# A change to a kernel

A Trainium2 kernel in raw Bass. Each change is traced through the code before it is run; then its result is given, and at the end why.

## The inputs

From the reference program:

~~~python
kernel_name = 'mk_adaln_d1_jaxref_r4_4f21b8'
~~~

The reference program's inputs, by name, type and shape:

~~~text
L0_attn_x: float32 [4, 1024, 256]
L0_attn_ln_gamma: float32 [256]
L0_attn_ln_beta: float32 [256]
L0_attn_q_gamma: float32 [64]
L0_attn_k_gamma: float32 [64]
L0_attn_w_q: float32 [256, 256]
L0_attn_w_k: float32 [256, 256]
L0_attn_w_v: float32 [256, 256]
L0_attn_w_o: float32 [256, 256]
L0_attn_b_o: float32 [256]
L0_ffn_wqkv: float32 [2, 256, 1536]
L0_ffn_q_scale: float32 [2, 64]
L0_ffn_k_scale: float32 [2, 64]
L0_ffn_wo: float32 [2, 512, 256]
L0_ffn_ln_g: float32 [2, 256]
L0_ffn_ln_b: float32 [2, 256]
L0_ffn_w1: float32 [2, 256, 1364]
L0_ffn_b1: float32 [2, 1364]
L0_ffn_w2: float32 [2, 682, 256]
L0_ffn_b2: float32 [2, 256]
L0_c: float32 [4, 256]
L0_wmod: float32 [256, 1536]
~~~

## The kernel

This version passes the check below. Parts that the changes do not touch are left out, as marked.

~~~python
from contextlib import ExitStack
import numpy as np
import concourse.bass as bass
from concourse import mybir
F32 = mybir.dt.float32
F32R = mybir.dt.float32r
U32 = mybir.dt.uint32
I32 = mybir.dt.int32
ALU = mybir.AluOpType
ACT = mybir.ActivationFunctionType
AX = mybir.AxisListType.X
P = 128
B, N, D = 4, 1024, 256
NT = N // P
KC = D // P
GH, HD = 4, 64
# ... lines 17 to 21 left out
LH = 8
INNER = LH * HD
PAIRS = LH // 2
HID = D * 4 * 2 // 3
NL = 2
NC = -(-HID // P)
CS = [HID // NC + (j < HID % NC) for j in range(NC)]
CO = [sum(CS[:j]) for j in range(NC)]
# ... lines 30 to 33 left out
QUAD = 4
GROUPS = NL * B * NT // QUAD
GL = GROUPS // NL
UNITS = GROUPS * QUAD
UL = UNITS // NL
ROUNDS = QUAD * PAIRS
HC = 2 * NC
# ... lines 41 to 44 left out
    def __init__(self, eng, sem, per_turn=0):
        self.eng, self.sem, self.per_turn, self.turn, self.n = eng, sem, per_turn, 0, 0
# ... lines 47 to 62 left out
def setup_block(nc, io, scratch, w, cols):
    with ExitStack() as ctx:
# ... lines 65 to 82 left out
        loaded = sem("loaded")
# ... lines 84 to 100 left out
        def _(sp):
            with nc.allow_non_contiguous_dma(reason="1024 words of c, transposed"):
                for k in range(KC):
                    sp.dma_start(c_t[:, k, :], io["c"].rearrange("b (k p) -> k p b", k=KC)[k]).then_inc(loaded, 16)
            sp.dma_start(wmod[:, :, :], io["wmod"].rearrange("(k p) n -> p k n", k=KC)).then_inc(loaded, 16)
            for i, name in enumerate(("wq", "wk", "wv", "wo")):
                sp.dma_start(raw[:, i, :, :], io[name].rearrange("(o p) n -> p o n", o=KC)).then_inc(loaded_w, 16)
            sp.dma_start(w["ident"][:, :], io["ident"]).then_inc(loaded_w, 16)
            for i, name in enumerate(("q_gamma", "k_gamma")):
                with nc.allow_non_contiguous_dma(reason="feature columns of the gains of q and k"):
                    for e in range(2):
                        sp.dma_start(w["g"][HD * e:HD * e + HD, i:i + 1], io[name].rearrange("(p a) -> p a", a=1)).then_inc(loaded_w, 16)
            sp.dma_start(w["bo"][:, :], io["bo"].unsqueeze(0).to_broadcast([P, D])).then_inc(loaded_w, 16)
            with nc.allow_non_contiguous_dma(reason="feature columns of the layer norm's gain and bias"):
                for i, name in enumerate(("ln_gamma", "ln_beta")):
                    sp.dma_start(w["ln"][:, i, :], io[name].rearrange("(k p) -> p k", k=KC)).then_inc(loaded_w, 16)
            sp.wait_ge(const_set, 2)
            for i, name in enumerate(("lg", "lb")):
                sp.dma_start(par[4 * i:4 * i + 4, :], io[name].rearrange("l (k p) -> (l k) p", k=KC)).then_inc(loaded_p, 16)
            for i in range(4):
                r, row = 8 + NC * i, io["b1"].rearrange("l (g n) -> (l g) n", g=2)[i]
                sp.dma_start(par[r:r + NF, 0:CS[0]], row[0:CO[NF]].rearrange("(c p) -> c p", c=NF)).then_inc(loaded_p, 16)
                sp.dma_start(par[r + NF:r + NC, 0:CS[-1]], row[CO[NF]:HID].rearrange("(c p) -> c p", c=NC - NF)).then_inc(loaded_p, 16)
            for l in range(2):
                sp.dma_start(raw1[:, l, :, :], io["w1"][l].rearrange("(k p) n -> p k n", k=KC)).then_inc(loaded_1, 16)
# ... lines 126 to 133 left out
        def _(act):
            act.wait_ge(loaded, 48)
            act.activation(c_exp[:, :, :], c_t[:, :, :], ACT.Exp, scale=-1.0).then_inc(exp_done, 1)
# ... lines 137 to 169 left out
        def _(dve):
# ... lines 171 to 173 left out
            dve.wait_ge(loaded, 48)
# ... lines 175 to 219 left out
        self.eng, self.level = eng, {}
    def wait_ge(self, sem, n):
        if self.level.get(id(sem), 0) < n:
            self.level[id(sem)] = n
            self.eng.wait_ge(sem, n)
# ... lines 225 to 248 left out
def attention_block(nc, io, scratch, w):
    with ExitStack() as ctx:
# ... lines 251 to 402 left out
        def _(eng):
# ... lines 404 to 453 left out
            def project(kind, i, ps):
                if kind == "xt":
                    n, k = divmod(i, KC)
                    t.wait_ge(xn_ready, 4 * n + 4)
                    for a in range(4):
                        last = eng.transpose(ps[:, P * a:P * a + P], x[:, n % 3, a, P * k:P * k + P], ident[:, :])
                elif kind == "qk":
                    n, a = divmod(i, 4)
                    t.wait_ge(xlo_ready, 2 * n + 2)
                    c = slice(P * a, P * a + P)
                    last = split3(eng, ps, [(x_hi[:, k, c], x_lo[:, k, c]) for k in range(KC)],
                                  [(hi[:, k, 0:A_QW], lo[:, k, 0:A_QW]) for k in range(KC)])
                elif kind == "v":
                    for e in range(2):
                        c = slice(P * (2 * (i % 2) + e), P * (2 * (i % 2) + e) + P)
                        last = split3(eng, ps[:, D * e:D * e + D], [(x_hi[:, k, c], x_lo[:, k, c]) for k in range(KC)],
                                      [(hi[:, k, A_QW:A_QW + D], lo[:, k, A_QW:A_QW + D]) for k in range(KC)])
                elif kind == "qt":
                    h, m = divmod(i, 4)
                    t.wait_ge(qn_ready, 4 * h + 4)
                    c = (D if m % 2 == 0 else 0) + P * (m // 2)
                    for a in range(4):
                        last = eng.transpose(ps[:, P * a:P * a + P], qk[:, (4 * h + a) % 8, c:c + P], ident[:, :])
                elif kind == "mx":
                    t.wait_ge(mxp_ready, i + 1)
                    last = eng.transpose(ps[:, 0:P], mxp[:, i % 2, :], ident[:, :])
                else:
                    b, a = i // 4, i % 4 // 2
                    t.wait_ge(y_ready, 4 * b + 3 + a)
                    for e in range(2):
                        c = slice(P * (2 * (i % 2) + e), P * (2 * (i % 2) + e) + P)
                        last = split3(eng, ps[:, D * e:D * e + D], [(y_hi[:, 2 * p + a, c], y_lo[:, 2 * p + a, c]) for p in range(2)],
                                      [(hi[:, p, 3 * D:4 * D], lo[:, p, 3 * D:4 * D]) for p in range(2)])
                last.then_inc(done[kind], 1)
# ... lines 488 to 505 left out
        def _(eng):
# ... lines 507 to 519 left out
            def evict(kind, i):
# ... lines 521 to 523 left out
                if kind == "xt":
# ... lines 525 to 527 left out
                    eng.activation(x_hi[:, k, :], ps, ACT.Identity, scale=ln[:, 0, k:k + 1], bias=ln[:, 1, k:k + 1]).then_inc(xhi_ready, 1)
# ... lines 529 to 541 left out
                elif kind == "v":
                    n, a = divmod(i, 2)
                    if n >= A_VR:
                        b, e = divmod(n - A_VR, 2)
                        t.wait_ge(pv_done, NT * (4 * b + 3) + 4 * e + 4)
                    eng.copy(v[:, n % A_VR, 2 * a:2 * a + 2, :], ps.rearrange("p (a d) -> p a d", a=2)).then_inc(v_ready, 1)
                else:
# ... lines 549 to 552 left out
                    else:
                        eng.activation(qt_place(i)[0], ps, ACT.Identity, scale=g[:, 2:3]).then_inc(th_ready, 1)
            def apply(c, col, what, ready):
                t.wait_ge(chain_ready, chains(c))
                eng.activation(what, what, ACT.Identity, scale=cr[:, c % 2, col:col + 1], bias=nmr[:, c % 2, col:col + 1]).then_inc(ready, 1)
            for n, j, R in ticks():
# ... lines 559 to 563 left out
                if at == NT - 1 and 0 <= U < A_UNITS:
                    t.wait_ge(pv_done, NT * (U + 1))
# ... lines 566 to 588 left out
        def _(eng):
# ... lines 590 to 596 left out
            eng.tensor_copy(one_r[:, :].rearrange("p (a d) -> p a d", a=2), one[:, :].unsqueeze(1).to_broadcast([P, 2, HD])).then_inc(preset, 1)
# ... lines 598 to 633 left out
            def evict(kind, i):
# ... lines 635 to 652 left out
                elif kind == "mx":
                    if i >= 2:
                        t.wait_ge(done["s"], NT * (i - 1))
                    eng.tensor_tensor(mrow[:, i % 2, :].rearrange("p (t n) -> p t n", t=4), ps[:, 0:P].unsqueeze(1).to_broadcast([P, 4, P]),
                                      blk[:, :, :], ALU.mult).then_inc(m_ready, 1)
                else:
# ... lines 659 to 661 left out
                    eng.tensor_tensor(ps, ps, ga[:, b % 2, :].unsqueeze(1).to_broadcast([P, 2, D]), ALU.mult).then_inc(t_ready, 1)
# ... lines 663 to 686 left out
            for n, j, R in ticks():
# ... lines 688 to 701 left out
                if j in (6, 7, 8, 9) and 0 <= n < A_HALVES:
# ... lines 703 to 705 left out
                    eng.tensor_reduce(ss[:, j - 6, :], scr[:, u % 2, :].rearrange("p (g d) -> p g d", d=HD), AX, ALU.add).then_inc(scr_used, 1)
# ... lines 707 to 721 left out
                if n == A_HALVES + 5 and j in (3, 7):
# ... lines 723 to 728 left out
                    eng.tensor_tensor(what, what, m3[:, 0, :].unsqueeze(1).to_broadcast([P, 2, D]), ALU.add).then_inc(h0v_ready, 1)
# ... lines 730 to 732 left out
        def _(eng):
# ... lines 734 to 736 left out
            for n, j, R in ticks():
# ... lines 738 to 774 left out
                if odd == 0 and 0 <= b < B and j in (2, 3, 5, 7):
                    i = 4 * b + (2, 3, 5, 7).index(j)
                    if not h0_last(i):
# ... lines 778 to 782 left out
                        eng.tensor_tensor(what, what, m3[:, 0, :].unsqueeze(1).to_broadcast([P, 2, D]), ALU.add).then_inc(h0_ready, 1)
        @block.sync
        def _(eng):
# ... lines 786 to 788 left out
            def load_x(h):
                if h >= 3:
                    t.wait_ge(done["xt"], 2 * (h - 3) + 2)
                eng.dma_start(x[:, h % 3, :, :], tokens(io["x"], h // 2, A_QW * (h % 2), 4)).then_inc(x_loaded[h % 3], 16)
            def load_rows(what, b, first, count, loaded):
                eng.dma_start(what, scratch["mod"][b:b + 1, D * first:D * (first + count)].to_broadcast([P, D * count])).then_inc(loaded, 16)
# ... lines 795 to 799 left out
            for n, j, R in ticks():
# ... lines 801 to 812 left out
                if odd == 0 and 0 <= b < B:
# ... lines 814 to 817 left out
                    if j in (2, 3, 11, 14):
# ... lines 819 to 823 left out
                        eng.dma_start(xr[:, i % 2, :, :], tokens(io["x"], b, 2 * P * (i % 4), 2)).then_inc(xr_loaded[i % 2], 16)
                if b == B - 1 and odd == 0 and j == 4:
                    t.wait_ge(done["xt"], 2 * (2 * B - 3) + 2)
                    for i in range(4 * B - 2, 4 * B):
                        eng.dma_start(xr_at(i), tokens(io["x"], b, 2 * P * (i % 4), 2)).then_inc(xe_loaded, 16)
# ... lines 829 to 851 left out
        before = self.holder.get(bank)
# ... lines 853 to 862 left out
def layers_block(nc, io, scratch, out, ident, cols):
    with ExitStack() as ctx:
# ... lines 865 to 871 left out
        w2 = [sb(f"w2_{s}", [P, NC, D], F32R) for s in ("hi", "lo")]
        scales = sb("scales", [P, 4, HD])
        tab = sb("tab", [P, NT, 4, HD])
# ... lines 875 to 881 left out
        t1 = sb("t1", [P, 2, 2 * LH, HD])
# ... lines 883 to 924 left out
        tab_ready = sem("tab_ready")
        wq_loaded, wo_loaded, w1_loaded, w2_loaded = (sem(f"{n}_loaded") for n in ("wq", "wo", "w1", "w2"))
        wq_hi, wo_hi, w1_hi, w2_hi = (sem(f"{n}_split") for n in ("wq", "wo", "w1", "w2"))
        wq_ready, wo_ready, w1_ready, w2_ready = (sem(f"{n}_ready") for n in ("wq", "wo", "w1", "w2"))
        piece_loaded = sem("piece_loaded")
# ... lines 930 to 990 left out
        AT_2 = [pt[:, i, :, :].rearrange("p c n -> p (c n)") for i in range(2)] + pieces[3:4]
# ... lines 992 to 994 left out
        def _(eng):
# ... lines 996 to 1002 left out
            def qkv(n, a):
# ... lines 1004 to 1006 left out
                w.wait_ge(wq_ready, KC if n < UL else KC + 2 * 3)
# ... lines 1008 to 1010 left out
            def qk_transpose(n):
                rows = t1[:, n % 2, :, :].rearrange("p h d -> p (h d)")
                for kind, c in (("q_t", 0), ("k_t", INNER)):
                    ps = fill(w, kind, n, "T")
                    w.wait_ge(rot_ready, n + 1)
                    for j in range(PAIRS):
                        last = eng.transpose(ps[:, P * j:P * j + P], rows[:, c + P * j:c + P * j + P], ident[:, :])
                    last.then_inc(done[kind][0], 1)
            def scores(n, c):
# ... lines 1020 to 1023 left out
                for e in range(2):
                    rows = slice(HD * e, HD * e + HD)
# ... lines 1026 to 1037 left out
            def values(n, c):
# ... lines 1039 to 1043 left out
                for e in range(2):
                    q = HD * (2 * c + e)
                    for v, s in enumerate(slots_of(n)):
                        last = eng.matmul(banks["O"][HD * e:HD * e + HD, P * c:P * c + P], vt[:, s, q:q + HD], pt[:, R % 2, 2 * e + v, :],
                                          start=(v == 0), stop=(v == windows(n) - 1))
                last.then_inc(pv_done, 1)
            def project(n):
                ps = fill(w, "wo", n, "T")
                w.wait_ge(o_ready, n + 1)
                w.wait_ge(wo_ready, 1 if n < UL else 3)
                split3(eng, ps[:, 0:D], [(o_hi[:, n % 2, c, :], o_lo[:, n % 2, c, :]) for c in range(PAIRS)],
                       [(wo[0][:, c, :], wo[1][:, c, :]) for c in range(PAIRS)]).then_inc(done["wo"][0], 1)
# ... lines 1056 to 1061 left out
            def hidden(m):
                q, j = divmod(m, NC)
                for kind, a, e in (("g", HID, 0), ("a", 0, 1)):
                    ps = fill(w, kind, m, f"A{2 * (m % 2) + e}")
                    w.wait_ge(f_ready, 2 * q + 2)
                    w.wait_ge(w1_ready, KC if m < HC * GL else KC + 6)
                    c = slice(CO[j] + a, CO[j] + a + CS[j])
                    split3(eng, ps[0:CS[j], 0:2 * P], [(w1[0][:, k, c], w1[1][:, k, c]) for k in range(KC)],
                           [(f_hi[:, q % 2, k, :], f_lo[:, q % 2, k, :]) for k in range(KC)]).then_inc(done[kind][0], 1)
            def outputs(m):
                q, j = divmod(m, NC)
# ... lines 1073 to 1079 stand in the diff
                    c = slice(P * i, P * i + P)
                    eng.matmul(ps, u_hi[0:n, s, c], w2[0][0:n, j, :], start=(j == 0 and i == 0), stop=False, skip_group_check=True)
                    eng.matmul(ps, u_hi[0:n, s, c], w2[1][0:n, j, :], start=False, stop=False, skip_group_check=True)
                    last = eng.matmul(ps, u_lo[0:n, s, c], w2[0][0:n, j, :], start=False, stop=(j == NC - 1), skip_group_check=True)
                last.then_inc(w2_done, 1)
            h_transpose(0), h_transpose(1)
            for g in range(-1, GROUPS + 1):
                first, following, m0 = QUAD * g, QUAD * (g + 1), HC * g
                if g == GROUPS:
                    for j in range(NC):
                        outputs(HC * (g - 1) + NC + j)
                    break
                if g >= 0:
                    for r in range(0, EARLY, 2):
                        if r >= 4:
                            p_transpose(*head(first, r - 4)), p_transpose(*head(first, r - 3))
                        scores(*head(first, r)), scores(*head(first, r + 1))
# ... lines 1097 to 1106 stand in the diff
                            values(*head(first, r - 4)), values(*head(first, r - 3))
                for k in range(SLOTS):
                    ahead = following < UNITS
                    r = EARLY + 2 * k
                    if g >= 0 and k < 4:
                        p_transpose(*head(first, r - 4)), p_transpose(*head(first, r - 3))
                    if g >= 0 and k < 2:
                        scores(*head(first, r)), scores(*head(first, r + 1))
# ... lines 1115 to 1122 stand in the diff
                            h_transpose(following + 1)
                        if k < 4:
                            values(*head(first, r - 4)), values(*head(first, r - 3))
                    if k in (4, 7) and ahead:
                        h_transpose(following + 1 + k // 3)
# ... lines 1128 to 1131 left out
                    if k in (10, 11) and ahead:
                        qk_transpose(following + k - 10)
# ... lines 1134 to 1136 left out
        def _(eng):
# ... lines 1138 to 1166 left out
            def exps(n, c):
# ... lines 1168 to 1170 left out
                for e in range(2):
                    w.wait_ge(sm_ready, 2 * R + e + 1)
                    row = sm[:, R % SS, e, 0:P * windows(n)]
                    eng.activation(row, row, ACT.Exp, bias=nb[:, R % SS, e:e + 1], scale=-1.0,
                                   accum_out=rsum[:, R % SS, e:e + 1]).then_inc(ex_ready, 1)
            def pt_out(n, c):
# ... lines 1177 to 1179 left out
                if n >= QUAD * (GL + 1):
                    w.wait_ge(w2_ready, 2 + 3)
# ... lines 1182 to 1196 left out
            def gelu(m):
# ... lines 1198 to 1201 left out
                if m >= HC * (GL - 1):
                    w.wait_ge(wq_ready, KC + 6)
                if m >= HC * GL:
                    w.wait_ge(w1_ready, KC + 6)
                c = 8 + 2 * NC * (m // (HC * GL)) + NC + j
                eng.activation(ge[0:CS[j], m % 2, :], ps[0:CS[j], 0:2 * P], ACT.Gelu, bias=cols[0:CS[j], c:c + 1]).then_inc(ge_ready, 1)
            def u_split(m):
# ... lines 1209 to 1212 left out
                eng.copy(u_hi[0:CS[j], m % US, :], up[0:CS[j], m % 3, :]).then_inc(uhi_ready, 1)
# ... lines 1214 to 1217 left out
            def first_w2_wo():
                w.wait_ge(w2_loaded, 32)
                eng.copy(w2[0][0:CS[0], 0:NF, :], raw_2[0:CS[0], 0:NF, :]).then_inc(w2_hi, 1)
                eng.copy(w2[0][0:CS[-1], NF:NC, :], raw_2[0:CS[-1], NF:NC, :]).then_inc(w2_hi, 1)
                w.wait_ge(wo_loaded, 16)
                eng.copy(wo[0][:, :, :].rearrange("p c n -> p (c n)"), raw_o).then_inc(wo_hi, 1)
            def first_w1():
                w.wait_ge(w1_loaded, 32)
                for k in range(KC):
                    eng.activation(w1[0][:, k, :], raw_1[k][:, 0:2 * HID], ACT.Copy, scale=cols[:, k:k + 1]).then_inc(w1_hi, 1)
            def piece_q(i):
                w.wait_ge(piece_loaded, 16 * (4 if i < 4 else 6))
# ... lines 1230 to 1232 left out
            def piece_o(i):
                w.wait_ge(piece_loaded, 16 * 10)
                filled(w, "wo", UL - 1)
                eng.copy(wo[0][:, 2 * i:2 * i + 2, :].rearrange("p c n -> p (c n)"), AT_O[i]).then_inc(wo_hi, 1)
            def piece_1(i):
                w.wait_ge(piece_loaded, 16 * (10 if i < 2 else 14))
                filled(w, "a", HC * GL - 1)
                k, s = divmod(i, 3)
# ... lines 1241 to 1247 stand in the diff
            first_wqkv()
            h_out(0), h_out(1)
            for g in range(-1, GROUPS):
                first, following, m0 = QUAD * g, QUAD * (g + 1), HC * g
                ahead = following < UNITS
                if g >= 0:
                    for r in range(EARLY):
# ... lines 1255 to 1261 left out
                        if r == 10 and ahead:
                            h_out(following)
                        if g == GL - 1:
                            for i in W_Q.get(r, ()):
                                piece_q(i)
                        if g == GL:
# ... lines 1268 to 1271 left out
                for k in range(SLOTS):
# ... lines 1273 to 1278 left out
                    if k < HC and ahead:
                        qkv_out(following + k // 3, k % 3)
# ... lines 1281 to 1288 stand in the diff
                        h_out(following + 1 + k // 3)
                    if k in (2, 5, 10, 12) and ahead:
                        squares(following + k // 3 - k // 10)
# ... lines 1292 to 1297 left out
                    if k in (11, 12) and ahead:
                        qk_out(following + k - 11)
# ... lines 1300 to 1303 left out
                if g >= 0:
                    u_split(m0 + HC - 1)
        @block.vector
        def _(eng):
# ... lines 1308 to 1317 left out
            def norms(q, also=None):
                w.wait_ge(sq_used, 2 * q + 2)
                n = 4 * LH
                link.done(eng.tensor_scalar(ss[:, q % 2, 0:n], ss[:, q % 2, 0:n], NORM_EPS ** 2, None, ALU.max))
                if also is not None:
                    j = 2 * (also % 2)
                    link.done(eng.tensor_scalar(ss[:, q % 2, n:n + 2], mv[:, j:j + 2, 1], LN_EPS, None, ALU.add))
# ... lines 1325 to 1334 stand in the diff
            def minima(n, c):
                R = PAIRS * n + c
                filled(w, "s", R)
                w.wait_ge(par_loaded, 16 * 3)
                w.wait_ge(w2_ready, 2)
# ... lines 1340 to 1357 left out
            def residual(n):
                ps = filled(w, "wo", n)
                x = xs[:, n % XS, 0:3:2, :]
                eng.tensor_tensor(x, ps[:, 0:D].rearrange("p (c n) -> p c n", c=2), x, ALU.add).then_inc(x1_ready, 1)
# ... lines 1362 to 1366 left out
            def deviation(q):
                j = 2 * (q % 2)
                link(eng.tensor_scalar(var[:, :], mv[:, j:j + 2, 1], LN_EPS, None, ALU.add))
# ... lines 1370 to 1376 stand in the diff
                    if n >= 2:
                        filled(w, "x_t", n - 2)
                    eng.tensor_scalar(xn[:, n % 2, :].rearrange("p (c n) -> p c n", c=2), xs[:, n % XS, 0:2, :],
                                      mv[:, n % QUAD, 0:1], scale[:, n % 2:n % 2 + 1], ALU.subtract, ALU.mult).then_inc(xn_ready, 1)
# ... lines 1381 to 1385 left out
            def up_out(m):
# ... lines 1387 to 1389 left out
                if m >= HC * (GL - 1):
                    w.wait_ge(wq_ready, KC + 6)
                if m >= HC * GL:
# ... lines 1393 to 1395 left out
                c = 8 + 2 * NC * (m // (HC * GL)) + j
                eng.scalar_tensor_tensor(out=up[0:CS[j], m % 3, :], in0=ps[0:CS[j], 0:2 * P], scalar=cols[0:CS[j], c:c + 1],
                                         in1=ge[0:CS[j], m % 2, :], op0=ALU.add, op1=ALU.mult).then_inc(up_ready, 1)
            def u_split(m):
                j = m % NC
                w.wait_ge(uhi_ready, m + 1)
                eng.tensor_tensor(u_lo[0:CS[j], m % US, :], up[0:CS[j], m % 3, :], u_hi[0:CS[j], m % US, :].bitcast(F32),
                                  ALU.subtract).then_inc(u_ready, 1)
            def y_out(q):
                ps = filled(w, "y", q)
                w.wait_ge(xb_ready, 2 * q + 2)
                y = yb[:, 2 * (q % 2):2 * (q % 2) + 2, :].rearrange("p a d -> p (a d)")
                eng.tensor_tensor(y, ps[:, :], y, ALU.add).then_inc(y_ready, 1)
            def first_wqkv():
                for k in range(KC):
                    w.wait_ge(wq_hi, k + 1)
                    eng.tensor_tensor(wqkv[1][:, k, :], raw_q[:, k, :], wqkv[0][:, k, :].bitcast(F32), ALU.subtract).then_inc(wq_ready, 1)
# ... lines 1413 to 1425 left out
            for g in range(-1, GROUPS + 1):
                first, following, m0 = QUAD * g, QUAD * (g + 1), HC * g
                ahead = following < UNITS
                if g == GROUPS:
                    u_split(m0 - 1)
                    y_out(2 * g - 2), y_out(2 * g - 1)
                    break
                if g >= 0:
# ... lines 1434 to 1441 stand in the diff
                        if r == 0 and g >= 1:
# ... lines 1443 to 1452 stand in the diff
                            h_split(following)
                        if g == GL:
                            for i in W_1.get(r - 1, ()):
                                piece_1(i)
                for k in range(SLOTS):
                    r = EARLY + 2 * k
                    if k in (5, 8) and ahead:
                        h_split(following + 2 + (k - 5) // 3)
                    if g >= 0:
# ... lines 1462 to 1467 left out
                        if k == 0:
                            residual(first + 1)
                            if ahead:
                                h_split(following + 1)
# ... lines 1472 to 1479 left out
                        if k == 4:
                            residual(first + 2)
                    if k >= 5 and g >= 0:
                        up_out(m0 + k - 5)
                    if k >= 6 and g >= 0:
# ... lines 1485 to 1493 stand in the diff
                                deviation(first // 2 + 1)
                                layer_norm(first // 2 + 1, rs)
                    if k == 7 and ahead:
                        norms(following // 2, also=first // 2 + 1 if g >= 0 else None)
                        if g >= 0:
                            layer_norm(first // 2 + 1, rn[:, (following // 2) % 2, 4 * LH:4 * LH + 2])
                    if k == 9 and g >= 0:
                        f_split(first + 2), f_split(first + 3)
# ... lines 1502 to 1508 stand in the diff
                    up_out(m0 + HC - 1)
                    u_split(m0 + HC - 2)
# ... lines 1511 to 1520 stand in the diff
                H2 = HD // 2
# ... lines 1522 to 1528 stand in the diff
                    eng.tensor_tensor(dst[:, :, :, lo:lo + H2], src[:, :, :, hi:hi + H2],
                                      table[:, :, 1, lo:lo + H2].unsqueeze(2).to_broadcast([P, 2, LH, H2]),
# ... lines 1531 to 1533 left out
                eng.tensor_tensor(t1[:, n % 2].rearrange("p (a h) d -> p a h d", a=2), src,
                                  table[:, :, 0, :].unsqueeze(2).to_broadcast([P, 2, LH, HD]), ALU.mult).then_inc(trig_ready, 1)
            def probabilities(n, c):
# ... lines 1537 to 1539 left out
                eng.tensor_tensor(row, row, rinv[:, R % SS, :].unsqueeze(2).to_broadcast([P, 2, P * windows(n)]), ALU.mult).then_inc(pn_ready, 1)
# ... lines 1541 to 1546 left out
            def finish(n):
# ... lines 1548 to 1551 left out
                w.wait_ge(gate_loaded, 16 * (i // NT + 1))
# ... lines 1553 to 1556 left out
            def first_w2_wo():
                w.wait_ge(w2_hi, 2)
                eng.tensor_tensor(w2[1][0:CS[0], 0:NF, :], raw_2[0:CS[0], 0:NF, :], w2[0][0:CS[0], 0:NF, :].bitcast(F32),
                                  ALU.subtract).then_inc(w2_ready, 1)
                eng.tensor_tensor(w2[1][0:CS[-1], NF:NC, :], raw_2[0:CS[-1], NF:NC, :], w2[0][0:CS[-1], NF:NC, :].bitcast(F32),
                                  ALU.subtract).then_inc(w2_ready, 1)
# ... lines 1563 to 1565 left out
            def piece_q(i):
# ... lines 1567 to 1569 left out
                eng.tensor_tensor(wqkv[1][:, k, c], AT_Q[i], wqkv[0][:, k, c].bitcast(F32), ALU.subtract).then_inc(wq_ready, 1)
# ... lines 1571 to 1573 left out
                                  wo[0][:, 2 * i:2 * i + 2, :].rearrange("p c n -> p (c n)").bitcast(F32), ALU.subtract).then_inc(wo_ready, 1)
            def piece_2(i):
                w.wait_ge(w2_hi, 2 + i + 1)
# ... lines 1577 to 1583 stand in the diff
                if g == GROUPS:
                    for n in range(first - QUAD, first):
                        finish(n)
                    break
                if g >= 0:
                    for r in range(EARLY):
                        if r >= 2 and r % 2 == 0:
                            probabilities(*head(first, r - 2)), probabilities(*head(first, r - 1))
                        if r in (2, 6) and g >= 1:
# ... lines 1593 to 1598 stand in the diff
                        if g == GL:
                            for i in W_O.get(r, ()):
                                piece_o(i)
                for k in range(SLOTS):
# ... lines 1603 to 1614 stand in the diff
                        first_w2_wo()
        @block.sync
        def _(eng):
            w = Once(eng)
            def load(n):
# ... lines 1620 to 1629 left out
                src = scratch["x"][l, b]
                eng.dma_start(xs[:, s, 0:3:2, :], src[t * P + 1:t * P + P + 1, :].rearrange("p (c n) -> p c n", c=2)).then_inc(xs_loaded[s], 16)
                eng.dma_start(xs[:, s, 1, :], src[t * P:t * P + P, P:D]).then_inc(xs_loaded[s], 16)
# ... lines 1633 to 1643 left out
            def load_base(n):
# ... lines 1645 to 1650 left out
                else:
                    w.wait_ge(w2_ready, 2 + 3)
                if t == 0:
                    if b:
                        w.wait_ge(gy_ready, i)
                    eng.dma_start(gate[:, :], scratch["gate"][b:b + 1, :].to_broadcast([P, D])).then_inc(gate_loaded, 16)
                eng.dma_start(base[:, n % 2, :], scratch["base"][b, t * P:t * P + P, :]).then_inc(base_loaded[n % 2], 16)
            def store(n):
                l, b, t = place(n)
                if l == 0:
                    w.wait_ge(y_ready, n // 2 + 1)
                    dst = scratch["x"][1, b, t * P + 1:t * P + P + 1, :]
                else:
# ... lines 1664 to 1671 stand in the diff
                    eng.dma_start(scales[:, 2 * i + 1, 0:HD // 2], row[:, HD // 2:HD].to_broadcast([P, HD // 2])).then_inc(tab_loaded, 16)
                    eng.dma_start(scales[:, 2 * i + 1, HD // 2:HD], row[:, 0:HD // 2].to_broadcast([P, HD // 2])).then_inc(tab_loaded, 16)
            def take(dst, src):
                eng.dma_start(dst, src).then_inc(piece_loaded, 16)
            def take_q():
                w.wait_ge(u_ready, HC * (GL - 1))
                filled(w, "x_t", UL - QUAD - 1)
                for i in range(6):
                    if i == 4:
                        w.wait_ge(wq_ready, KC + 2)
                    k, s = divmod(i, 3)
                    take(AT_Q[i], io["wqkv"][1, P * k:P * k + P, 512 * s:512 * s + 512])
            def take_1(i):
                k, s = divmod(i, 3)
                take(AT_1[i][:, 0:W1C[s].stop - W1C[s].start], io["w1"][1, P * k:P * k + P, W1C[s]])
            def take_rest():
                w.wait_ge(u_ready, HC * GL)
                filled(w, "x_t", UL - 1)
                w.wait_ge(wq_ready, KC + 6)
                for i in range(2):
                    take(AT_O[i].rearrange("p (c n) -> p c n", c=2), io["f_wo"][1, 2 * P * i:2 * P * i + 2 * P, :].rearrange("(c p) n -> p c n", c=2))
                take_1(0), take_1(1)
                w.wait_ge(wo_ready, 3)
# ... lines 1695 to 1711 stand in the diff
            eng.dma_start(raw_o.rearrange("p (c n) -> p c n", c=PAIRS), io["f_wo"][0].rearrange("(c p) n -> p c n", c=PAIRS)).then_inc(wo_loaded, 16)
            for k in range(KC):
                eng.dma_start(raw_1[k][:, 0:2 * HID], io["w1"][0, P * k:P * k + P, :]).then_inc(w1_loaded, 16)
            eng.dma_start(mask[:, :, :], io["mask"]).then_inc(par_loaded, 16)
            for l in range(NL):
                eng.dma_start(b2[:, l, :], io["b2"][l:l + 1, :].to_broadcast([P, D])).then_inc(par_loaded, 16)
            for g in range(GROUPS):
                first, following = QUAD * g, QUAD * (g + 1)
                ahead = following < UNITS
                def quarter(i):
                    if ahead:
                        load(following + i)
                if g == 0:
                    top(0)
                quarter(0)
# ... lines 1727 to 1746 stand in the diff
            store(UNITS - 2), store(UNITS - 1)
            for j in range(QUAD):
                w.wait_ge(y_stored[j], 16 * GROUPS)
def constants():
    f32 = np.float32
    half = np.arange(0, HD, 2, dtype=f32)
    pos = np.arange(N, dtype=f32)
    freqs = pos[:, None] * (f32(1.0) / f32(10000.0) ** (half / f32(HD)))
    xbase = (half + f32(0.4 * HD)) / f32(1.4 * HD)
    scale = xbase[None, :] ** ((pos[:, None] - N // 2) / f32(P // 2))
    cos, sin = np.cos(freqs), np.sin(freqs)
    tabs = [np.concatenate(t, axis=-1) for f in (scale, 1.0 / scale)
            for t in ((cos * f, cos * f), (-sin * f, sin * f))]
    tabs[0], tabs[1] = -QK_SCALE * tabs[0], -QK_SCALE * tabs[1]
    rope = np.stack(tabs, axis=1).reshape(NT, P, 4, HD)
    q, k = np.arange(P)[:, None], np.arange(P)[None, :]
    own = np.where(k <= q, 0.0, BIG)
    before = np.where(k >= q, 0.0, BIG)
# ... lines 1765 to 1767 left out
def build(nc, io, out, kind="Internal"):
    def dram(name, shape):
        return nc.dram_tensor(name, shape, F32, kind=kind).ap() if kind != "Internal" else nc.dram_tensor(name, shape, F32).ap()
# ... lines 1771 to 1776 left out
    with ExitStack() as ctx:
# ... lines 1778 to 1781 left out
        with ExitStack() as inner:
# ... lines 1783 to 1786 left out
            setup_block(nc, io, scratch, w, cols)
            attention_block(nc, io, scratch, w)
        layers_block(nc, io, scratch, out, ident, cols)
_INS = {"x": "L0_attn_x", "ln_gamma": "L0_attn_ln_gamma", "ln_beta": "L0_attn_ln_beta", "q_gamma": "L0_attn_q_gamma",
# ... lines 1791 to 1793 left out
        "w1": "L0_ffn_w1", "b1": "L0_ffn_b1", "w2": "L0_ffn_w2", "b2": "L0_ffn_b2", "c": "L0_c", "wmod": "L0_wmod"}
def kernel(**inputs):
# ... lines 1796 to 1800 left out
    io = {k[3:]: nc.dram_tensor(k, a.shape, mybir.dt.from_np(a.dtype), kind="ExternalInput").ap() for k, a in arrays.items()}
# ... lines 1802 to 1805 left out
~~~

## The check

Each version is built for the chip and then run in the instruction-level simulator with its race detector on. The run must end, and the outputs must be finite and agree with the reference within bounds. A version can fail by a data race, a semaphore race, a deadlock, NaN or inf, wrong values, a read of memory that it has not written, or a refusal by the build. The simulator fills memory that was never written with NaN and refuses most reads of bytes that still belong to an earlier tile.

## Change 1, to the kernel above

~~~diff
--- before.py
+++ after.py
@@ -1073,7 +1073,7 @@
                 if j == 0:
                     fill(w, "y", q, "OP"[q % 2])
                 w.wait_ge(u_ready, m + 1)
-                w.wait_ge(w2_ready, 2 if m < HC * GL else 2 + 3)
+                w.wait_ge(w2_ready, 2 if m < HC * GL else 2 + min(j // 2 + 1 + 3 * (q - 2 * GL), 3))
                 n, s = CS[j], m % US
                 for i in range(2):
                     ps = banks["OP"[q % 2]][:, D * i:D * i + D]
@@ -1097,10 +1097,10 @@
                         if g >= 1:
                             for j in OUT_AT.get(r, ()):
                                 outputs(HC * (g - 1) + NC + j)
+                        if r in (6, 8):
+                            qk_transpose(first + 2 + (r - 6) // 2)
                         if r == 8:
                             project(first)
-                        if r in (6, 8):
-                            qk_transpose(first + 2 + (r - 6) // 2)
                         if r == 10 and following < UNITS:
                             h_transpose(following)
                         if r >= 4:
@@ -1115,8 +1115,8 @@
                     if k < HC and ahead:
                         qkv(following + k // 3, k % 3)
                     if g >= 0:
-                        if k in (0, 4, 6):
-                            project(first + (1, 0, 2, 3)[k // 2])
+                        if k in (0, 4, 5):
+                            project(first + max(1, k - 2))
                         if k == 3:
                             x_transpose(first), x_transpose(first + 1)
                         if k == 0 and ahead:
@@ -1241,7 +1241,7 @@
                 n = W1C[s].stop - W1C[s].start
                 eng.activation(w1[0][:, k, W1C[s]], AT_1[i][:, 0:n], ACT.Copy, scale=cols[:, 2 + k:3 + k]).then_inc(w1_hi, 1)
             def piece_2(i):
-                w.wait_ge(piece_loaded, 16 * 17)
+                w.wait_ge(piece_loaded, 16 * (15 if i == 0 else 17))
                 filled(w, "y", 2 * GL - 1)
                 n = CS[2 * i]
                 eng.copy(w2[0][0:n, 2 * i:2 * i + 2, :].rearrange("p c n -> p (c n)"), AT_2[i][0:n, :]).then_inc(w2_hi, 1)
@@ -1281,8 +1281,8 @@
                     if g >= 0:
                         if k < 2:
                             exps(*head(first, r)), exps(*head(first, r + 1))
-                        if g == GL and k in (6, 7, 8):
-                            piece_2(k - 6)
+                        if g == GL and k in (7, 9, 11):
+                            piece_2((k - 7) // 2)
                         if k == 3:
                             f_out(first), f_out(first + 1)
                     if (k in (4, 7) or k == 0 and g >= 0) and ahead:
@@ -1325,10 +1325,12 @@
                     n += 2
                 link.wait()
                 rsqrt(eng, link, rn[:, q % 2, 0:n], ss[:, q % 2, 0:n], ra[:, 0:n])
-            def rotated(n):
+            def added(n):
                 w.wait_ge(trig_ready, 3 * n + 3)
                 a = t1[:, n % 2]
                 eng.tensor_tensor(a, a, t2[:, n % 2], ALU.add).then_inc(t2_used, 1)
+            def rotated(n):
+                a = t1[:, n % 2]
                 w.wait_ge(t2_used, n + 1)
                 eng.tensor_tensor(a, a, rn[:, (n // 2) % 2, 2 * LH * (n % 2):2 * LH * (n % 2) + 2 * LH].unsqueeze(2).to_broadcast([P, 2 * LH, HD]),
                                   ALU.mult).then_inc(rot_ready, 1)
@@ -1370,7 +1372,7 @@
                 rsqrt(eng, link, rs[:, :], var[:, :], tmp[:, :])
             def layer_norm(q, scale):
                 if q >= (UL - QUAD) // 2:
-                    w.wait_ge(wq_ready, KC + 6)
+                    w.wait_ge(wq_ready, KC + 3)
                 if q >= UL // 2:
                     w.wait_ge(w1_ready, KC + 6)
                 for n in (2 * q, 2 * q + 1):
@@ -1434,8 +1436,6 @@
                     for r in range(EARLY):
                         if r == 8:
                             o_split(first)
-                        if r == 4 and g >= 1:
-                            y_out(2 * g - 1)
                         if r >= 2 and r % 2 == 0:
                             inverse(*head(first, r - 2)), inverse(*head(first, r - 1))
                         minima(*head(first, r))
@@ -1443,10 +1443,12 @@
                             u_split(m0 - 1)
                         if r == 1 and g >= 1:
                             y_out(2 * g - 2)
-                        if r == 3:
-                            norms(first // 2 + 1)
-                        if r in (5, 7):
-                            rotated(first + 2 + (r - 5) // 2)
+                        if r in (3, 6):
+                            added(first + 1 + r // 3)
+                        if r in (4, 7):
+                            rotated(first + 1 + r // 3)
+                        if r == 5 and g >= 1:
+                            y_out(2 * g - 1)
                         if r == 9:
                             residual(first)
                         if r == 11 and ahead:
@@ -1485,9 +1487,9 @@
                         u_split(m0 + k - 6)
                     if g >= 0:
                         if k == 5:
+                            residual(first + 3)
+                        if k == 6:
                             moments(first + 2)
-                        if k == 6:
-                            residual(first + 3)
                         if k == 7:
                             moments(first + 3)
                             if not ahead:
@@ -1502,7 +1504,10 @@
                     if k in (3, 6, 11, 13) and ahead:
                         sums(following + k // 3 - 1)
                     if k in (8, 9) and ahead:
+                        added(following + k - 8)
                         rotated(following + k - 8)
+                    if k == 14 and ahead:
+                        norms(following // 2 + 1)
                     if g == -1 and k == 7:
                         first_w1()
                 if g >= 0:
@@ -1511,10 +1516,10 @@
         @block.gpsimd
         def _(eng):
             w = Once(eng)
-            def tables(l):
+            def tables(l, i):
+                part = tab[:, NT // 4 * i:NT // 4 * i + NT // 4, :, :].rearrange("p t c d -> p t (c d)")
                 w.wait_ge(tab_loaded, 16 * 7 * (l + 1))
-                eng.tensor_tensor(tab[:, :, :, :].rearrange("p t c d -> p t (c d)"), tab[:, :, :, :].rearrange("p t c d -> p t (c d)"),
-                                  scales[:, :, :].rearrange("p c d -> p (c d)").unsqueeze(1).to_broadcast([P, NT, 4 * HD]),
+                eng.tensor_tensor(part, part, scales[:, :, :].rearrange("p c d -> p (c d)").unsqueeze(1).to_broadcast([P, NT // 4, 4 * HD]),
                                   ALU.mult).then_inc(tab_ready, 1)
             def trig(n):
                 l, b, t = place(n)
@@ -1522,7 +1527,7 @@
                 src = qk[:, n % 3].rearrange("p (a h) d -> p a h d", a=2)
                 dst = t2[:, n % 2].rearrange("p (a h) d -> p a h d", a=2)
                 table = tab[:, t].rearrange("p (a s) d -> p a s d", a=2)
-                w.wait_ge(tab_ready, l + 1)
+                w.wait_ge(tab_ready, 4 * (l + 1))
                 w.wait_ge(qk_ready, 2 * n + 2)
                 w.wait_ge(sq_used, n + 1)
                 for lo, hi in ((0, H2), (H2, 0)):
@@ -1577,7 +1582,8 @@
                 n = CS[2 * i]
                 eng.tensor_tensor(w2[1][0:n, 2 * i:2 * i + 2, :].rearrange("p c n -> p (c n)"), AT_2[i][0:n, :],
                                   w2[0][0:n, 2 * i:2 * i + 2, :].rearrange("p c n -> p (c n)").bitcast(F32), ALU.subtract).then_inc(w2_ready, 1)
-            tables(0)
+            for i in range(4):
+                tables(0, i)
             for g in range(-1, GROUPS + 1):
                 first, following, m0 = QUAD * g, QUAD * (g + 1), HC * g
                 ahead = following < UNITS
@@ -1593,6 +1599,8 @@
                             finish(first - 4 + r // 3), finish(first - 3 + r // 3)
                         if r == 10:
                             x_bias(first)
+                        if g == GL - 1 and r in (8, 9, 10, 11):
+                            tables(1, r - 8)
                         if g == GL - 1:
                             for i in W_Q.get(r, ()):
                                 piece_q(i)
@@ -1603,12 +1611,10 @@
                     r = EARLY + 2 * k
                     if k < 3 and g >= 0:
                         probabilities(*head(first, r - 2)), probabilities(*head(first, r - 1))
-                    if g == GL and k in (6, 7, 8):
-                        piece_2(k - 6)
+                    if g == GL and k in (7, 9, 11):
+                        piece_2((k - 7) // 2)
                     if k in (1, 5, 7) and g >= 0:
                         x_bias(first + 1 + (k - 1) // 3)
-                    if g == GL - 1 and k == 3:
-                        tables(1)
                     if k in (4, 7, 12, 14) and ahead:
                         trig(following + {4: 0, 7: 1, 12: 2, 14: 3}[k])
                     if g == -1 and k == 5:
@@ -1664,8 +1670,9 @@
                     w.wait_ge(y2_ready, n - UL + 1)
                     dst = out[b, t * P:t * P + P, :]
                 eng.dma_start(dst, yb[:, n % QUAD, :]).then_inc(y_stored[n % QUAD], 16)
-            def tables(l):
+            def table(l):
                 eng.dma_start(tab[:, :, :, :].rearrange("p t c d -> p t (c d)"), io["rope"].rearrange("t p c d -> p t (c d)")).then_inc(tab_loaded, 16)
+            def scale(l):
                 for i, name in enumerate(("q_scale", "k_scale")):
                     row = io[name][l:l + 1, :]
                     eng.dma_start(scales[:, 2 * i, :], row.to_broadcast([P, HD])).then_inc(tab_loaded, 16)
@@ -1695,17 +1702,16 @@
                 w.wait_ge(w1_ready, KC + 2)
                 for i in range(2, 6):
                     take_1(i)
-            def take_2():
+            def take_2(i):
                 w.wait_ge(w1_ready, KC + 6)
                 w.wait_ge(pv_done, PAIRS * QUAD * (GL + 1))
-                for i in range(3):
-                    n = CS[2 * i]
-                    take(AT_2[i][0:n, :].rearrange("p (c n) -> p c n", c=2),
-                         io["w2"][1, CO[2 * i]:CO[2 * i] + 2 * n, :].rearrange("(c p) n -> p c n", c=2))
+                n = CS[2 * i]
+                take(AT_2[i][0:n, :].rearrange("p (c n) -> p c n", c=2),
+                     io["w2"][1, CO[2 * i]:CO[2 * i] + 2 * n, :].rearrange("(c p) n -> p c n", c=2))
             load(0), load(1)
             eng.dma_start(raw_q, io["wqkv"][0].rearrange("(k p) n -> p k n", k=KC)).then_inc(wq_loaded, 16)
             load(2), load(3)
-            tables(0)
+            table(0), scale(0)
             w2_v = io["w2"]
             eng.dma_start(raw_2[0:CS[0], 0:NF, :], w2_v[0, 0:CO[NF], :].rearrange("(c p) n -> p c n", c=NF)).then_inc(w2_loaded, 16)
             eng.dma_start(raw_2[0:CS[-1], NF:NC, :], w2_v[0, CO[NF]:HID, :].rearrange("(c p) n -> p c n", c=NC - NF)).then_inc(w2_loaded, 16)
@@ -1727,20 +1733,25 @@
                 if g == GL - 1:
                     take_q()
                     w.wait_ge(trig_ready, 3 * UL)
-                    tables(1)
+                    table(1)
                 if g == GL:
                     take_rest()
+                if g == 1:
+                    w.wait_ge(tab_ready, 4)
+                    scale(1)
                 if g >= 1:
                     store(first - 2), store(first - 1)
                 shift(first)
                 quarter(1)
                 shift(first + 1)
                 quarter(2)
-                if g == GL:
-                    take_2()
                 shift(first + 2)
                 quarter(3)
+                if g == GL:
+                    take_2(0)
                 shift(first + 3)
+                if g == GL:
+                    take_2(1), take_2(2)
                 load_base(first), load_base(first + 1)
                 store(first), store(first + 1)
                 load_base(first + 2), load_base(first + 3)
~~~

### Trace

1. Hunks in diff order.
- PE `outputs`: graded wait on `w2_ready`.
- PE: `qk_transpose` before `project` at r=8; the last `project` moves from k=6 to k=5 (bank "T").
- ACT `piece_2`: `piece_loaded` threshold 16*15 for i=0; slots k=7,9,11.
- DVE: `rotated` split into `added` and `rotated` (`t1`, `t2`, `rn`); `layer_norm` waits `wq_ready` KC+3; `y_out`, `norms`, `residual` and `moments` moved.
- Pool: `tables` in four parts (`tab_ready` to 4 per layer), layer 1's at g=GL-1, r=8..11; `piece_2` slots.
- SP: `tables` becomes `table` + `scale` (`tab_loaded`); `scale(1)` at g=1; `take_2(i)` split around `shift(first + 3)`.

2. Constants. GROUPS = 2*4*8/4 = 16, GL = 8, UNITS = 64, UL = 32. HID = 682, NC = 6, CS = [114,114,114,114,113,113], HC = 12, KC = 2. Rounds 12 to 15 fall at k<2, so EARLY = 12.

3. `outputs`. m=96 gives q=16. j=0,1 wait for 3, j=2,3 for 4, j=4,5 for 5. `piece_2(i)` writes `w2` columns 2i and 2i+1 on Pool after ACT's `w2_hi`, and Pool issues the pieces in order. For q=17, `min(j // 2 + 1 + 3, 3)` is 3. Each j finds its own piece finished, so the graded wait closes.

4. `project`. `max(1, k - 2)` gives 1, 2, 3 at k=0, 4, 5: every unit once. DVE takes `residual(first + 3)` at k=5 as well. Whether `o_split(first + 3)` stands before it on DVE lies in left-out lines; no finding. At r=8 the swap keeps `project(first)` before DVE's `residual(first)` at r=9.

5. DVE rotation. `added` runs at r=3,6 for units first+2 and first+3, `rotated` at r=4,7 for the same units; PE's transposes of them come at r=6,8. For following units, `added` then `rotated` run at k=8,9. `rotated` keeps `w.wait_ge(t2_used, n + 1)`, so its read of `t1` follows the add's completion even on one engine. The Trainium skill's VectorE page says that a same-engine read-after-write needs such a semaphore. Closed by that wait.

6. `norms(following // 2 + 1)` at k=14 needs `sq_used` for units following+2 and +3. Their `sums` run at k=11 and 13 on the same queue, after `squares` at 10 and 12. The `rn` slot q % 2 was last read by `rotated` two pairs earlier, at r=7 at the latest. The trip g=-1 makes `norms(1)`, which group 0 reads at r=4. Closed.

7. `layer_norm` with KC+3. Which piece shares `xn` is not printed in full. The reuse can be read partly: `take_q` waits KC+2 before pieces 4 and 5, so those two reuse the buffers of pieces 0 and 1; `gelu` and `up_out` still wait KC+6; `load_base` waits on `w2_ready`, which fits a piece lying in `base`. A threshold of three pieces fits `xn` as piece 2. The mapping itself is left out; no finding.

8. Tables. Layer 0: one table DMA and six scale DMAs make 112; four Pool parts bring `tab_ready` to 4. `scale(1)` at g=1 waits for 4, so all reads of the old scales are over and the wait for 112 has been passed. It adds 96, then `table(1)` at g=7 adds 16: 224, awaited as `16 * 7 * 2`. `table(1)` follows `w.wait_ge(trig_ready, 3 * UL)`, so layer 0's readers are done. `trig(32)` waits for 8. The counts close.

9. Could Pool stop at r=8 of g=7? `tables(1, 0)` needs `table(1)`, which SP issues after `take_q`, whose fifth load needs `wq_ready` KC+2 from Pool's pieces 0 and 1. That requires `W_Q` to place these before r=8; `W_Q` is left out. Open, not a finding.

10. `piece_loaded`. Loads in order: six of wqkv, two of wo, six of w1 make 14, then three of w2. Earlier thresholds: `16 * (4 if i < 4 else 6)`. Loads 5 and 6 are issued after `wq_ready` KC+2, hence after the wait for 64 was passed, and only four loads could have met that wait. `16 * (10 if i < 2 else 14)`: the four later w1 loads follow `w.wait_ge(w1_ready, KC + 2)`, again after 160 was passed. Each partial threshold is separated from later increments.

11. The new threshold is 16*15 = 240 for `piece_2(0)`. At g=8 SP runs `take_2(0)`, `shift(first + 3)`, then `take_2(1), take_2(2)`. Is anything between that holds the last two until ACT has passed 240? `take_2` has `w.wait_ge(w1_ready, KC + 6)` and `w.wait_ge(pv_done, PAIRS * QUAD * (GL + 1))`; both were met at `take_2(0)` and `Once` emits neither again. Neither concerns `w2_ready` or `piece_loaded`.

12. Could `shift(35)` supply the order? Its body is left out. By its place, it serves unit 35 around its `residual`, at k=5 on DVE, fed by `project` at k=5 on PE. `piece_2(0)` is at k=7 on ACT. PE's `outputs` of this group, which need `w2_ready`, need u splits that DVE begins at k=6. So the residual it would depend on is upstream of `piece_2(0)`, and a wait there gives no order after ACT's wait.

13. Effect. From 224, three DMAs of 16 increments each can be in flight. A level of 240 can be made of, say, 10 from load 15 and 6 from load 16. The Trainium skill's DMA page says that completion is not FIFO per issuing engine and that two DMAs in flight on one semaphore can let such a wait pass before the first has landed. ACT's `eng.copy(w2[0][0:n, ...], AT_2[0])` could then read `pt` bytes still being written. The old wait for 17 needed every load and was safe.

14. Remaining places: the later `take_2(0)` still follows `pv_done` 144, so `pt` is free of its readers; ACT and Pool use the same new slots 7, 9, 11, and `piece_2(1)` and `(2)` wait for the full 272. These close.

15. Weighing. The wait for 240 can be met by increments of different loads under any printed order; the `W_Q` placement and the `xn` mapping are only open. The forecast is a semaphore race on `piece_loaded` at `piece_2(0)`, with the data hazard on `AT_2[0]` as its consequence.

Verdict before the run: it fails with a semaphore race (chance of passing: 10 in 100).

### Result

The version failed with a semaphore race.

~~~text
SemaphoreRace: Activation (I-19425) waits for semaphore $207 l_piece_loaded >= 240, which can be met by SP (I-28723) (incremented it to 240) and also by SP (I-28729) (incremented it to 272): on hardware the wait may pass after either.
~~~

## Trying a fix

Steps 11 to 13 found it: Activation's wait for `piece_loaded` >= 240 is `piece_2(0)`; the rival increments, up to 272, come from `take_2(1), take_2(2)`. These must be issued after load 15's increments; a wait on SP supplies that without tying SP to ACT's slot.

~~~diff
--- before.py
+++ after.py
@@ -1752,4 +1752,5 @@
                 shift(first + 3)
                 if g == GL:
+                    w.wait_ge(piece_loaded, 16 * 15)
                     take_2(1), take_2(2)
                 load_base(first), load_base(first + 1)
~~~

At SP's wait only fifteen loads have been issued, so 240 means that all have landed; the last two increments then follow those that ACT counted. SP waits only for its own earlier DMAs, so no new cycle over engines arises, and the total stays 272. The remaining risk is a second fault in left-out lines, such as the buffer behind `wq_ready` KC + 3 or the placement in `W_Q`; it weighs moderately. Chance of passing: 82 in 100.

The patched version passed the check.

The run confirms the cause: with `w.wait_ge(piece_loaded, 16 * 15)` on SP the check passes; no chip ran the patched version. The patch cures the fault and keeps change 1 whole. It gives up the overlap of the first `w2` load with the other two. Waiting there for `w2_hi` 3 would also give an order, but tie SP to ACT. The change's other hunks were tested only together.

## Why change 1 failed

A wait for a partial count is safe against an increment that is ordered after the wait, or after the increments that it counted. The Trainium skill's DMA page gives the reason: loads in flight on one semaphore can fill its count before the first has landed. Before the change, `piece_2(0)` waited for `16 * 17`, all the loads, so no uncounted increment existed. A chip could be harmed too: `eng.copy` could read stale bytes of `AT_2[0]`.

The trace in hindsight. Steps 11 and 13 decide it and hold. Step 11 asks only what holds the last two loads until ACT has passed its wait; order after the fifteenth load's landing is enough, and the patch supplies that. Step 12 reasoned about `shift`, whose body is left out; the message confirms that it gave no order. Steps 4, 7 and 9 left open the place of `o_split(first + 3)`, the buffer behind KC+3 and `W_Q`. The patched version keeps those lines and passes, so in the simulator none of the three is a fault.

To carry over. When a wait takes a partial count of a semaphore that several DMA loads share, check that every increment it does not count is ordered after that wait or after the increments that it counted. If neither holds, put a wait that gives one of these orders before the later loads, or give them another semaphore.
